# A change to a kernel

A Trainium2 kernel in Tile for eight cores. Each change is traced through the code before it is run; then its result is given, and at the end why.

## The inputs

From the reference program:

~~~python
kernel_name = 'mk_seq_postln_d1_jaxref_r4_c0cd9e'
~~~

The reference program's inputs, by name, type and shape, before any split over the cores:

~~~text
L0_attn_x: bfloat16 [8, 512, 256]
L0_attn_w_qkv: bfloat16 [768, 256]
L0_attn_w_proj: bfloat16 [256, 256]
L0_attn_q_norm_w: bfloat16 [16]
L0_attn_k_norm_w: bfloat16 [16]
L0_ffn_norm_weight: bfloat16 [256]
L0_ffn_router_w: bfloat16 [8, 256]
L0_ffn_sw1: bfloat16 [256, 1024]
L0_ffn_sb1: bfloat16 [1024]
L0_ffn_sw2: bfloat16 [1024, 256]
L0_ffn_sb2: bfloat16 [256]
L0_ffn_ew1: bfloat16 [8, 256, 1024]
L0_ffn_eb1: bfloat16 [8, 1024]
L0_ffn_ew2: bfloat16 [8, 1024, 256]
L0_ffn_eb2: bfloat16 [8, 256]
~~~

## The kernel

This version passes the check below.

~~~python
import ml_dtypes
import numpy as np
from concourse import mybir, bass
from concourse.libnrt import PhysicalAddress, get_dma_mask_from_physical, logical_to_physical_core_id
BF = mybir.dt.bfloat16
F32 = mybir.dt.float32
U32 = mybir.dt.uint32
ACT = mybir.ActivationFunctionType
ALU = mybir.AluOpType
AX = mybir.AxisListType
T = 512
D = 256
NH = 16
HD = 16
H = 1024
E = 8
NT = 4
C = 96
NC = E * C // 128
def input_shard_spec():
    return {"L0_attn_x": (("core_a", "core_b", "hbm"), None, None)}
def _consts():
    eye = np.eye(128)
    perm = np.zeros((128, 128))
    for f in range(128):
        i = f % 16
        if i < 8:
            perm[f + 8, f] = 1.0
        else:
            perm[f - 8, f] = 1.0
    p = np.arange(128)
    bones = (p[:, None] // 16 == p[None, :] // 16).astype(np.float64)
    upper = np.triu(np.ones((128, 128)), k=1)
    ones = np.ones((128, 128))
    sel = np.zeros((128, 256))
    for f in range(128):
        sel[f % 16, f] = 1.0
        sel[(f + 8) % 16, 128 + f] = 1.0
    iota = np.broadcast_to(np.arange(1, C + 1), (128, C))
    cb = np.concatenate([eye, perm, bones, upper, ones, sel, iota], axis=1)
    freqs = 32.0 ** (-np.arange(0, HD, 2, dtype=np.float64) / HD)
    ang = freqs[(p % 16) % 8][:, None] * np.arange(T)[None, :]
    cs = np.concatenate([np.cos(ang), np.sin(ang) * np.where(p % 16 < 8, -1.0, 1.0)[:, None]], axis=1)
    small = np.zeros((128, 16))
    small[:, 0] = 1e-6
    small[:, 1] = 1e-5
    small[:, 2] = 1e-13
    small[:, 3] = np.where((p // 16) % 2 == 0, 0.0, -30000.0)
    small[:, 4] = np.where((p // 16) % 2 == 1, 0.0, -30000.0)
    small[:, 8:16] = np.arange(8)[None, :]
    cf = np.concatenate([small, eye], axis=1)
    bf = ml_dtypes.bfloat16
    return cb.astype(bf), cs.astype(bf), np.ascontiguousarray(cf.astype(np.float32))
def kernel(tc, ins, outs):
    nc = tc.nc
    cb, cs, cf = _consts()
    cb_d = nc.inline_tensor(cb, name="const_b")
    cs_d = nc.inline_tensor(cs, name="const_cs")
    cf_d = nc.inline_tensor(cf, name="const_f")
    with tc.sbuf_pool(name="cst", bufs=1) as cst, tc.sbuf_pool(name="wk", bufs=2) as wk, tc.sbuf_pool(name="pp", bufs=4) as pp, tc.sbuf_pool(name="hp", bufs=6) as hp:
        body(nc, tc, ins, outs[0], (cb_d, cs_d, cf_d), cst, wk, pp, hp)
def drain(g):
    for _ in g:
        pass
def wait(n):
    for _ in range(n):
        yield
def body(nc, tc, ins, out, consts, cst, wk, pp, hp):
    pid = nc.sync.partition_id()
    nc.scalar.preload_act_table_set("natural_log_exp_and_others")
    cb = cst.tile([128, 896 + C], BF, name="cb")
    cs = cst.tile([128, 2, T], BF, name="cs")
    cf = cst.tile([128, 144], F32, name="cf")
    x_sb = cst.tile([128, NT, D], BF, name="x_sb")
    wqkv = cst.tile([128, 6, D], BF, name="wqkv")
    wproj = cst.tile([128, 2, D], BF, name="wproj")
    wcol = cst.tile([16, 2], BF, name="wcol")
    nwb = cst.tile([128, D], BF, name="nwb")
    nc.scalar.dma_start(out=wqkv[:], in_=ins["L0_attn_w_qkv"].rearrange("(n p) d -> p n d", p=128))
    nc.sync.dma_start(out=cb[:], in_=consts[0][:])
    nc.sync.dma_start(out=x_sb[:], in_=ins["L0_attn_x"][0].rearrange("(n p) d -> p n d", p=128))
    nc.sync.dma_start(out=cf[:], in_=consts[2][:])
    nc.sync.dma_start(out=wcol[:, 0:1], in_=ins["L0_attn_q_norm_w"][:].unsqueeze(1))
    nc.sync.dma_start(out=wcol[:, 1:2], in_=ins["L0_attn_k_norm_w"][:].unsqueeze(1))
    nc.sync.dma_start(out=cs[:].rearrange("p a t -> p (a t)"), in_=consts[1][:])
    nc.sync.dma_start(out=wproj[:], in_=ins["L0_attn_w_proj"].rearrange("(n p) d -> p n d", p=128))
    nc.sync.dma_start(out=nwb[:], in_=ins["L0_ffn_norm_weight"][:].unsqueeze(0).broadcast_to([128, D]))
    rw = cst.tile([E, D], BF, name="rw")
    nc.sync.dma_start(out=rw[:], in_=ins["L0_ffn_router_w"][:, :])
    bias1 = cst.tile([72, 128], BF, name="bias1")
    nc.sync.dma_start(out=bias1[0:64, :], in_=ins["L0_ffn_eb1"].rearrange("e (b p) -> (e b) p", p=128))
    nc.sync.dma_start(out=bias1[64:72, :], in_=ins["L0_ffn_sb1"].rearrange("(b p) -> b p", p=128))
    b2 = cst.tile([E + 1, D], BF, name="b2")
    nc.sync.dma_start(out=b2[0:E, :], in_=ins["L0_ffn_eb2"][:, :])
    nc.sync.dma_start(out=b2[E:E + 1, :], in_=ins["L0_ffn_sb2"][:].unsqueeze(0))
    w1 = []
    w2 = []
    for e in range(E + 1):
        w1.append(cst.tile([128, 2, H], BF, name=f"w1_{e}"))
        w2.append(cst.tile([128, 8, D], BF, name=f"w2_{e}"))
    for e in [E] + list(range(E)):
        s2 = ins["L0_ffn_sw2"] if e == E else ins["L0_ffn_ew2"][e]
        nc.sync.dma_start(out=w2[e][:], in_=s2.rearrange("(k p) h -> p k h", p=128))
    for e in [E] + list(range(E)):
        s1 = ins["L0_ffn_sw1"] if e == E else ins["L0_ffn_ew1"][e]
        nc.sync.dma_start(out=w1[e][:], in_=s1.rearrange("(k p) h -> p k h", p=128))
    ident = cb[:, 0:128]
    perm = cb[:, 128:256]
    bones = cb[:, 256:384]
    upper = cb[:, 384:512]
    ones = cb[:, 512:640]
    iotac = cb[:, 896:896 + C]
    iota8 = cf[:, 8:16]
    ident32 = cf[:, 16:144]
    eps_qk = cf[:, 0:1]
    eps_ln = cf[:, 1:2]
    eps2 = cf[:, 1:3]
    warm = cst.tile([128, 512], BF, name="warm")
    nc.vector.memset(warm[:], 1.0)
    vaug = cst.tile([128, NT, NH, 17], BF, name="vaug")
    nc.gpsimd.memset(vaug[:, :, :, 16:17], 1.0)
    comb = cst.tile([128, NT, E + 1], BF, name="comb")
    nc.gpsimd.memset(comb[:, :, E:E + 1], 1.0)
    xT = cst.tile([128, 2, T], BF, name="xT")
    wT = cst.tile([128, 2, 8, 128], BF, name="wT")
    wvT = cst.tile([128, 2, D], BF, name="wvT")
    wpT = cst.tile([128, 2, D], BF, name="wpT")
    qP = [cst.tile([128, 2, T], BF, name=f"qP{i}") for i in range(2)]
    kP = [cst.tile([128, 2, T], BF, name=f"kP{i}") for i in range(2)]
    rwT = cst.tile([128, 2, E], F32, name="rwT")
    b1T = cst.tile([128, 72], F32, name="b1T")
    nb1T = cst.tile([128, 72], F32, name="nb1T")
    bsel = cst.tile([128, E + 1, 8 * (E + 1) + 1], BF, name="bsel")
    nc.gpsimd.memset(bsel[:], 0.0)
    b2c = cst.tile([E + 1, D], BF, name="b2c")
    hT = cst.tile([128, 2, T], BF, name="hT")
    hn = cst.tile([128, NT, D], BF, name="hn")
    x1 = cst.tile([128, NT, D], F32, name="x1")
    rr1 = cst.tile([128, NT, 2], F32, name="rr1")
    mv = cst.tile([128, NT, 2], F32, name="mv")
    M = cst.tile([128, NT, E], BF, name="M")
    Dm = [cst.tile([128, E * C], BF, name=f"Dm{t}") for t in range(NT)]
    DT = [cst.tile([128, NC, 128], BF, name=f"DT{t}") for t in range(NT)]
    cT = cst.tile([E + 1, T], BF, name="cT")
    hS = cst.tile([128, 8, T], BF, name="hS")
    xg = [cst.tile([128, 2, E, C], BF, name=f"xg{i}") for i in range(2)]
    eo = [cst.tile([128, NC, D], BF, name=f"eo{i}") for i in range(2)]
    mine = [cst.tile([128, D], BF, name=f"mine{t}") for t in range(NT)]
    every = [cst.tile([128, 8, D], BF, name=f"every{t}") for t in range(NT)]
    with tc.psum_pool(name="psG", bufs=2) as psG, tc.psum_pool(name="psF", bufs=1) as psF:
        def gtile(shape, dt):
            return psG.tile(shape, dt, name="g")
        pools = {"f": psF, "e": psF}
        nf = [0]
        free_g = []
        def ftile(shape, dt=F32, fixed=False):
            nf[0] += not fixed
            if pools["f"] is psF or nf[0] % 4 == 0:
                return psF.tile(shape, dt, name="f")
            if nf[0] % 4 == 2 and free_g:
                return psG.tile(shape, dt, name="g")
            return pools["f"].tile(shape, dt, name="f")
        def etile(shape, dt=F32):
            return pools["e"].tile(shape, dt, name="f" if pools["e"] is psF else "e")
        po_now = []
        in_attn = []
        def dummy(n=1):
            for _ in range(n):
                nc.tensor.matmul(po_now[0][:, 272:512], lhsT=ident, rhs=warm[:, 0:240], start=True, stop=True)
        def front(psS):
            p = gtile([128, 512], F32)
            for i in range(8):
                nc.tensor.matmul(p[:], lhsT=warm[:, 0:128], rhs=warm[:], start=True, stop=True)
            ws = psS.tile([128, 2, 8, 128], BF, name="s")
            order = (0, 2, 1, 3)
            for half in range(2):
                for k in range(2):
                    for c in range(2):
                        n = order[2 * half + c]
                        src = wqkv[:, n, k * 128:(k + 1) * 128]
                        nc.tensor.transpose(ws[:, k, 4 * half + 2 * c, :], src, ident)
                        nc.tensor.matmul(ws[:, k, 4 * half + 2 * c + 1, :], lhsT=src, rhs=perm, is_transpose=True, start=True, stop=True)
                if half == 0:
                    nc.vector.tensor_copy(wT[:, :, 0:4, :], ws[:, :, 0:4, :])
                    for k in range(2):
                        p = ftile([128, T], BF)
                        for t in range(NT):
                            nc.tensor.transpose(p[:, t * 128:(t + 1) * 128], x_sb[:, t, k * 128:(k + 1) * 128], ident)
                        (nc.vector.tensor_copy if k else nc.scalar.copy)(xT[:, k, :], p[:])
                else:
                    nc.scalar.copy(wT[:, :, 4:8, :], ws[:, :, 4:8, :])
            p = gtile([128, 2, 2], F32)
            nc.tensor.matmul(p[:, 0, :], lhsT=cb[0:16, 640:768], rhs=wcol[:], start=True, stop=True)
            nc.tensor.matmul(p[:, 1, :], lhsT=cb[0:16, 768:896], rhs=wcol[:], start=True, stop=True)
            wf = cst.tile([128, 2, 2], F32, name="wf")
            nc.vector.tensor_copy(wf[:], p[:])
            dst = [(qP, 0, 0), (kP, 0, 1), (qP, 1, 0), (kP, 1, 1)]
            def vpart():
                p = gtile([128, 2, D], BF)
                for k in range(2):
                    for n in range(2):
                        nc.tensor.transpose(p[:, k, n * 128:(n + 1) * 128], wqkv[:, 4 + n, k * 128:(k + 1) * 128], ident)
                nc.vector.tensor_copy(wvT[:], p[:])
            def project(c):
                s = psS.tile([128, 2, 512], F32, name="s")
                for r in range(2):
                    for k in range(2):
                        nc.tensor.matmul(s[:, r, :], lhsT=wT[:, k, 2 * c + r, :], rhs=xT[:, k, :], start=(k == 0), stop=(k == 1))
                sq = wk.tile([128, 512], BF, name="sq")
                nc.scalar.activation(sq[:], s[:, 0, :], ACT.Square)
                return s, sq
            def values(t):
                pv = gtile([128, D], F32)
                for k in range(2):
                    nc.tensor.matmul(pv[:], lhsT=xT[:, k, t * 128:(t + 1) * 128], rhs=wvT[:, k, :], start=(k == 0), stop=(k == 1))
                nc.vector.tensor_copy(vaug[:, t, :, 0:16], pv[:].rearrange("p (h d) -> p h d", d=HD))
            def rotate(c, s, sq):
                outp, oc, wi = dst[c]
                pss = ftile([128, 512])
                nc.tensor.matmul(pss[:], lhsT=bones, rhs=sq[:], start=True, stop=True)
                ln = wk.tile([128, 512], F32, name="ln", bufs=1)
                nc.scalar.activation(ln[:], pss[:], ACT.Ln, bias=eps_qk, scale=1.0 / HD)
                rs = wk.tile([128, 2, 512], BF, name="rs")
                for par in range(2):
                    nc.scalar.activation(rs[:, par, :], ln[:], ACT.Exp, bias=cf[:, 3 + par:4 + par], scale=-0.5)
                t1 = wk.tile([128, 512], BF, name="t1")
                t2 = wk.tile([128, 512], BF, name="t2", bufs=1)
                nc.vector.scalar_tensor_tensor(t1[:], s[:, 0, :], wf[:, 0, wi:wi + 1], cs[:, 0, :], ALU.mult, ALU.mult)
                nc.vector.scalar_tensor_tensor(t2[:], s[:, 1, :], wf[:, 1, wi:wi + 1], cs[:, 1, :], ALU.mult, ALU.mult)
                nc.vector.tensor_tensor(t1[:], t1[:], t2[:], ALU.add)
                for par in range(2):
                    nc.vector.tensor_tensor(outp[par][:, oc, :], t1[:], rs[:, par, :], ALU.mult)
            pr = [project(0)]
            vpart()
            for c in range(4):
                if c < 3:
                    pr.append(project(c + 1))
                dummy(4)
                rotate(c, *pr[c])
                dummy(4)
                values(c)
                dummy(12 if c == 3 else 2)
        def small_weights():
            p = gtile([128, 2, D], BF)
            for k in range(2):
                for n in range(2):
                    nc.tensor.transpose(p[:, k, n * 128:(n + 1) * 128], wproj[:, n, k * 128:(k + 1) * 128], ident)
            nc.vector.tensor_copy(wpT[:], p[:])
            p = gtile([128, 2 * E + 72], BF)
            for k in range(2):
                nc.tensor.transpose(p[:, k * E:(k + 1) * E], rw[:, k * 128:(k + 1) * 128], ident[0:E, 0:E])
            nc.tensor.transpose(p[:, 2 * E:2 * E + 72], bias1[:], ident[0:72, 0:72])
            nc.vector.tensor_copy(b1T[:], p[:, 2 * E:2 * E + 72])
            nc.vector.tensor_scalar(nb1T[:], p[:, 2 * E:2 * E + 72], -1.0, None, ALU.mult)
            nc.vector.tensor_copy(bsel[:, :, 0:8 * (E + 1):E + 1], p[:, 2 * E:2 * E + 72].rearrange("p (e b) -> p e b", b=8))
            nc.vector.tensor_scalar(rwT[:].rearrange("p k e -> p (k e)"), p[:, 0:2 * E], -1.0, None, ALU.mult)
        ats = {}
        po_of = {}
        def steps_of(qt):
            nb = qt + 1
            if nb == 1:
                return [[[8 * c + 2 * j + par for c in range(2) for par in range(2)] for j in (j0, j0 + 2)] for j0 in range(2)]
            if nb == 2:
                return [[[8 * c + 2 * j + par for par in range(2)] for j in (j0, j0 + 2)] for c in range(2) for j0 in range(2)]
            return [[[8 * c + 2 * j + par] for j in (j0, j0 + 2)] for c in range(2) for j0 in range(2) for par in range(2)]
        def scores(qt, heads):
            qs = slice(qt * 128, (qt + 1) * 128)
            nb = qt + 1
            npk = len(heads[0])
            s = psS.tile([128, 2, 512], F32, name="s")
            P = pp.tile([128, 2, 4, 128], BF, name="P")
            for gi in range(npk):
                for kb in range(nb):
                    for bank in range(2):
                        i, c = heads[bank][gi] % 8, heads[bank][gi] // 8
                        j, par = i // 2, i % 2
                        b = gi * nb + kb
                        nc.tensor.matmul(s[:, bank, b * 128:(b + 1) * 128], lhsT=kP[par][32 * j:32 * j + 32, c, kb * 128:(kb + 1) * 128],
                                         rhs=qP[par][32 * j:32 * j + 32, c, qs], start=True, stop=True)
            w = npk * nb
            nc.scalar.activation(P[:, :, 0:w, :], s[:, :, 0:w * 128].rearrange("p a (b q) -> p a b q", q=128), ACT.Exp, scale=0.25)
            blk = P[:, :, qt:w:nb, :] if npk > 1 else P[:, :, qt, :]
            nc.gpsimd.affine_select(blk, blk, pattern=[[0, 2], [0, npk], [1, 128]] if npk > 1 else [[0, 2], [1, 128]], compare_op=ALU.is_ge, fill=0.0, base=0, channel_multiplier=-1)
            return P
        def pv(qt, heads, P, last):
            nb = qt + 1
            if qt not in po_of:
                po_of[qt] = po_now[0] = psO.tile([128, 512], F32, name="po")
            po = po_of[qt][:, 0:272].rearrange("p (h d) -> p h d", d=17)
            for bank in range(2):
                for gi, h in enumerate(heads[bank]):
                    for kb in range(nb):
                        nc.tensor.matmul(po[:, h, :], lhsT=P[:, bank, gi * nb + kb, :], rhs=vaug[:, kb, h, :], start=(kb == 0), stop=(kb == nb - 1))
            if last:
                with tc.high_priority():
                    rden = wk.tile([128, NH], F32, name="rden")
                    nc.vector.reciprocal(rden[:], po[:, :, 16])
                    at = wk.tile([128, NH, HD], BF, name="at")
                    nc.vector.tensor_tensor(at[:], po[:, :, 0:16], rden[:].unsqueeze(2).broadcast_to([128, NH, HD]), ALU.mult)
                ats[qt] = at
        def post(g, gaps):
            t0 = 2 * g
            tt = slice(t0, t0 + 2)
            ps = slice(g * 256, (g + 1) * 256)
            yield from wait(gaps[0])
            pt = gtile([128, 2, 2, 128], BF)
            for t in range(2):
                atf = ats[t0 + t][:].rearrange("p h d -> p (h d)")
                for k in range(2):
                    nc.tensor.transpose(pt[:, k, t, :], atf[:, k * 128:(k + 1) * 128], ident)
            aT = wk.tile([128, 2, 2, 128], BF, name="aT", bufs=1)
            (nc.scalar.copy if g else nc.vector.tensor_copy)(aT[:], pt[:])
            yield from wait(gaps[1])
            py = gtile([128, 2, D], F32)
            for t in range(2):
                for k in range(2):
                    nc.tensor.matmul(py[:, t, :], lhsT=aT[:, k, t, :], rhs=wpT[:, k, :], start=(k == 0), stop=(k == 1))
            y = x1[:, tt, :]
            nc.vector.tensor_tensor(y, py[:], x_sb[:, tt, :], ALU.add)
            st = wk.tile([128, 2, 6], F32, name="st")
            for t in range(2):
                nc.vector.bn_stats(st[:, t, :], y[:, t, :])
            for t in range(2):
                nc.vector.bn_aggr(mv[:, t0 + t, :], st[:, t, :])
            ve = wk.tile([128, 2, 2], F32, name="ve")
            nc.vector.tensor_tensor(ve[:], eps2.unsqueeze(1).broadcast_to([128, 2, 2]), mv[:, tt, 1:2].broadcast_to([128, 2, 2]), ALU.add)
            nc.scalar.activation(ve[:], ve[:], ACT.Ln)
            nc.scalar.activation(rr1[:, tt, :], ve[:], ACT.Exp, scale=-0.5)
            hf = wk.tile([128, 2, D], F32, name="hf", bufs=1)
            for t in range(2):
                nc.vector.scalar_tensor_tensor(hf[:, t, :], y[:, t, :], mv[:, t0 + t, 0:1], nwb[:], ALU.subtract, ALU.mult)
            yield from wait(gaps[2])
            pt = gtile([128, 2, 2, 128], F32)
            for t in range(2):
                for k in range(2):
                    nc.tensor.transpose(pt[:, k, t, :], hf[:, t, k * 128:(k + 1) * 128], ident32)
            h32 = wk.tile([128, 2, 2, 128], F32, name="h32", bufs=1)
            (nc.scalar.copy if g else nc.vector.tensor_copy)(h32[:], pt[:])
            for t in range(2):
                nc.vector.tensor_scalar(hn[:, t0 + t, :], hf[:, t, :], rr1[:, t0 + t, 1:2], None, ALU.mult)
            yield from wait(gaps[3])
            pl = gtile([128, 2, E], F32)
            for t in range(2):
                for k in range(2):
                    nc.tensor.matmul(pl[:, t, :], lhsT=h32[:, k, t, :], rhs=rwT[:, k, :], start=(k == 0), stop=(k == 1))
            pr = wk.tile([128, 2, E], F32, name="pr", bufs=1)
            for t in range(2):
                nc.scalar.activation(pr[:, t, :], pl[:, t, :], ACT.Exp, scale=rr1[:, t0 + t, 1:2])
            nc.vector.tensor_scalar(pr[:], pr[:], 1.0, None, ALU.add)
            nc.vector.reciprocal(pr[:], pr[:])
            m8 = wk.tile([128, 2, 8], F32, name="m8")
            i8 = wk.tile([128, 2, 8], U32, name="i8")
            for t in range(2):
                nc.vector.max(m8[:, t, :], pr[:, t, :])
            for t in range(2):
                nc.vector.max_index(i8[:, t, :], m8[:, t, :], pr[:, t, :])
            fi = wk.tile([128, 2, 2], F32, name="fi")
            nc.vector.tensor_copy(fi[:], i8[:, :, 0:2])
            oh = wk.tile([128, 2, 2, E], BF, name="oh", bufs=1)
            nc.vector.tensor_tensor(oh[:], iota8.unsqueeze(1).unsqueeze(1).broadcast_to([128, 2, 2, E]), fi[:].unsqueeze(3).broadcast_to([128, 2, 2, E]), ALU.is_equal)
            nc.vector.tensor_tensor(M[:, tt, :], oh[:, :, 0, :], oh[:, :, 1, :], ALU.add)
            pt = gtile([128, 2, 2, 128], BF)
            for t in range(2):
                for k in range(2):
                    nc.tensor.transpose(pt[:, k, t, :], hn[:, t0 + t, k * 128:(k + 1) * 128], ident)
            nc.scalar.copy(hT[:, :, ps], pt[:].rearrange("p k t q -> p k (t q)"))
            yield from wait(gaps[4])
            yield "routed"
            pc = gtile([128, 2, E], F32)
            nc.tensor.matmul(pc[:, 0, :], lhsT=upper, rhs=M[:, t0, :], start=True, stop=True)
            nc.tensor.matmul(pc[:, 1, :], lhsT=ones, rhs=M[:, t0, :], start=True, stop=False)
            nc.tensor.matmul(pc[:, 1, :], lhsT=upper, rhs=M[:, t0 + 1, :], start=False, stop=True)
            ps1 = wk.tile([128, 2, E], BF, name="ps1")
            nc.vector.scalar_tensor_tensor(ps1[:], pc[:], 1.0, M[:, tt, :], ALU.add, ALU.mult)
            for t in range(2):
                nc.vector.tensor_tensor(Dm[t0 + t][:].rearrange("p (e c) -> p e c", c=C), iotac.unsqueeze(1).broadcast_to([128, E, C]),
                                        ps1[:, t, :].unsqueeze(2).broadcast_to([128, E, C]), ALU.is_equal)
            sm = wk.tile([128, 2, 1], F32, name="sm")
            nc.vector.scalar_tensor_tensor(sm[:], m8[:, :, 0:1], 1e-6, m8[:, :, 1:2], ALU.add, ALU.add)
            nc.vector.reciprocal(sm[:], sm[:])
            nc.vector.tensor_tensor(pr[:], pr[:], sm[:].broadcast_to([128, 2, E]), ALU.mult)
            nc.vector.tensor_tensor(comb[:, tt, 0:E], M[:, tt, :], pr[:], ALU.mult)
        Dw = [cst.tile([128, E * C], BF, name=f"Dw{t}") for t in range(2)]
        def weigh(g):
            for t in range(2):
                nc.gpsimd.tensor_tensor(Dw[t][:].rearrange("p (e c) -> p e c", c=C), Dm[2 * g + t][:].rearrange("p (e c) -> p e c", c=C),
                                        comb[:, 2 * g + t, 0:E].unsqueeze(2).broadcast_to([128, E, C]), ALU.mult)
            for t in (2 * g, 2 * g + 1):
                nc.gpsimd.tensor_scalar(x1[:, t, :], x1[:, t, :], mv[:, t, 0:1], rr1[:, t, 0:1], ALU.subtract, ALU.mult)
        def slot_major(g):
            p = gtile([E + 1, 256], BF)
            for t in range(2):
                nc.tensor.transpose(p[:, t * 128:(t + 1) * 128], comb[:, 2 * g + t, :], ident)
            nc.scalar.copy(cT[:, g * 256:(g + 1) * 256], p[:])
            for t in range(2):
                pt = gtile([128, NC, 128], BF)
                for i in range(NC):
                    nc.tensor.transpose(pt[:, i, :], Dw[t][:, i * 128:(i + 1) * 128], ident)
                (nc.scalar.copy if t else nc.vector.tensor_copy)(DT[2 * g + t][:], pt[:])
                yield
        def relu_bias(o, p, b, n):
            with tc.high_priority():
                nc.vector.tensor_tensor(o, p, nb1T[:, b:b + n].unsqueeze(2).broadcast_to([128, n, p.shape[2]]), ALU.max)
        def relu(o, p, b, n):
            for i in range(n):
                with tc.high_priority():
                    nc.scalar.activation(o[:, i, :], p[:, i, :], ACT.Relu, bias=b1T[:, b + i:b + i + 1])
        HS, HE = 0, 3
        def correction():
            p = ftile([E + 1, D], fixed=True)
            flat = bsel[:].rearrange("p e x -> p (e x)")
            todo = [(e, hb) for e in [E] + list(range(E)) for hb in range(HS if e == E else HE, 8)]
            for i, (e, hb) in enumerate(todo):
                o = e * (8 * (E + 1)) + hb * (E + 1)
                nc.tensor.matmul(p[:], lhsT=flat[:, o:o + E + 1], rhs=w2[e][:, hb, :], start=(i == 0), stop=(i == len(todo) - 1))
                yield
            nc.vector.tensor_tensor(b2c[:], p[:], b2[:], ALU.add)
        def shared(g):
            ps = slice(g * 256, (g + 1) * 256)
            for h0 in range(0, 8, 2):
                p = ftile([128, 2, 256])
                for hb in (h0, h0 + 1):
                    for k in range(2):
                        nc.tensor.matmul(p[:, hb - h0, :], lhsT=w1[E][:, k, hb * 128:(hb + 1) * 128], rhs=hT[:, k, ps], start=(k == 0), stop=(k == 1))
                (relu_bias if h0 >= HS else relu)(hS[:, h0:h0 + 2, ps], p, 64 + h0, 2)
                yield
        def dispatch(g):
            for k in range(2):
                for o, n in ((0, 512), (512, 256)):
                    p = ftile([128, n])
                    for t in (2 * g, 2 * g + 1):
                        nc.tensor.matmul(p[:], lhsT=hn[:, t, k * 128:(k + 1) * 128], rhs=Dm[t][:, o:o + n], start=(t % 2 == 0), stop=(t % 2 == 1))
                    with tc.high_priority():
                        (nc.vector.tensor_copy if o else nc.scalar.copy)(xg[g][:, k].rearrange("p e c -> p (e c)")[:, o:o + n], p[:])
                    yield
        def experts(g):
            hid = []
            def fc2(q):
                sets = [((1, 32, 64, 0, 0), (2, 0, 64, 0, 64)), ((0, 0, 64, 1, 0), (3, 32, 64, 2, 64)),
                        ((0, 64, 32, 1, 64), (1, 0, 32, 1, 96), (2, 64, 32, 2, 0), (3, 0, 32, 2, 32))]
                pt = {}
                for si, pieces in enumerate(sets):
                    for hb in range(8):
                        for j, c0, n, ch, pp0 in pieces:
                            if ch not in pt:
                                pt[ch] = etile([128, D])
                            nc.tensor.matmul(pt[ch][pp0:pp0 + n, :], lhsT=hid[4 * q + j][:, hb, c0:c0 + n], rhs=w2[4 * q + j][:, hb, :], start=(hb == 0), stop=(hb == 7))
                    if si == 0:
                        with tc.high_priority():
                            nc.vector.tensor_copy(eo[g][:, 3 * q + 1, :], pt[0][:])
                    yield
                with tc.high_priority():
                    nc.scalar.copy(eo[g][:, 3 * q, :], pt[1][:])
                    nc.vector.tensor_copy(eo[g][:, 3 * q + 2, :], pt[2][:])
                yield
            for e in range(E):
                hid.append(hp.tile([128, 8, C], BF, name="hid"))
                for h0, h1 in ((0, HE), (HE, 8)):
                    p = ftile([128, h1 - h0, C])
                    for hb in range(h0, h1):
                        for k in range(2):
                            nc.tensor.matmul(p[:, hb - h0, :], lhsT=w1[e][:, k, hb * 128:(hb + 1) * 128], rhs=xg[g][:, k, e, :], start=(k == 0), stop=(k == 1))
                    (relu_bias if h0 else relu)(hid[e][:, h0:h1, :], p, e * 8 + h0, h1 - h0)
                    yield
                if e == 4:
                    yield from fc2(0)
            yield from fc2(1)
        def combine(g):
            for t in (2 * g, 2 * g + 1):
                qs = slice(t * 128, (t + 1) * 128)
                p = etile([128, D])
                for hb in range(8):
                    nc.tensor.matmul(p[:], lhsT=hS[:, hb, qs], rhs=w2[E][:, hb, :], start=(hb == 0), stop=False)
                nc.tensor.matmul(p[:], lhsT=cT[:, qs], rhs=b2c[:], start=False, stop=False)
                yield
                for i in range(NC):
                    nc.tensor.matmul(p[:], lhsT=DT[t][:, i, :], rhs=eo[g][:, i, :], start=False, stop=(i == NC - 1))
                y = wk.tile([128, D], F32, name="y2")
                nc.vector.tensor_tensor(y[:], p[:], x1[:, t, :], ALU.add)
                st = wk.tile([128, 6], F32, name="st2")
                nc.vector.bn_stats(st[:], y[:])
                m2 = wk.tile([128, 2], F32, name="m2")
                nc.vector.bn_aggr(m2[:], st[:])
                rr = wk.tile([128, 2], F32, name="rr2")
                nc.scalar.activation(rr[:, 0:1], m2[:, 1:2], ACT.Ln, bias=eps_ln)
                nc.scalar.activation(rr[:, 1:2], rr[:, 0:1], ACT.Exp, scale=-0.5)
                nc.vector.tensor_scalar(mine[t][:], y[:], m2[:, 0:1], rr[:, 1:2], ALU.subtract, ALU.mult)
                yield
        def ffn(g):
            yield from shared(g)
            yield from dispatch(g)
            for i, u in enumerate(experts(g)):
                if i == 4:
                    weigh(g)
                yield
            yield from slot_major(g)
            yield from combine(g)
        fa, fb = ffn(0), ffn(1)
        posts = [post(0, (1, 1, 3, 2, 3, 0, 4)), post(1, (2, 1, 7, 3, 6, 0, 8))]
        routed = set()
        live = []
        done = object()
        fill = correction()
        def slot(n_ffn):
            for g in list(live):
                r = next(posts[g], "done")
                if r == "routed":
                    routed.add(g)
                    if g == 0:
                        drain(fill)
                        dummy(6)
                elif r == "done":
                    live.remove(g)
            if 0 in routed:
                for _ in range(n_ffn):
                    next(fa, None)
                if in_attn:
                    dummy(2)
            else:
                for _ in range(3):
                    if next(fill, done) is done:
                        dummy()
        pe_order = tc.manual_schedule(engines={mybir.EngineType.PE, mybir.EngineType.Pool})
        pe_order.__enter__()
        with tc.psum_pool(name="psS", bufs=2) as psS, tc.psum_pool(name="psO", bufs=1) as psO:
            in_attn.append(True)
            po_now.append(psO.tile([128, 512], F32, name="po"))
            po_of[0] = po_now[0]
            front(psS)
            steps = [(qt, h) for qt in range(NT) for h in steps_of(qt)]
            pend = []
            def flush():
                qt, h, P = pend.pop(0)
                last = h == steps_of(qt)[-1]
                pv(qt, h, P, last)
                if last and qt % 2:
                    live.append(qt // 2)
            for n, (qt, h) in enumerate(steps):
                pend.append((qt, h, scores(qt, h)))
                if n == 1:
                    small_weights()
                if len(pend) > 2:
                    flush()
                if n > 1:
                    slot(1)
                else:
                    dummy(5)
            while pend:
                flush()
                slot(1)
        with tc.psum_pool(name="psF2", bufs=2) as psF2, tc.psum_pool(name="psE", bufs=3) as psE:
            pools["f"], pools["e"] = psF2, psE
            in_attn.clear()
            while live:
                slot(1)
            drain(fa)
            free_g.append(True)
            drain(fb)
            pe_order.__exit__(None, None, None)
            with tc.collective(replica_groups=[list(range(8))], shared_outs=[v[:] for v in every], sems=NT) as cc:
                for arm in tc.SwitchCoreId([mybir.EngineType.Pool], n=256):
                    node = arm.node_id_4
                    r = arm.logical % 8
                    base = arm.logical - r
                    phys = [logical_to_physical_core_id(base + i, node, trn_type="TRN2") for i in range(8)]
                    root = PhysicalAddress.from_phys(phys[0], node_id=node)
                    for t in range(NT):
                        cc.remote_dma(every[t][:, r, :], mine[t][:], remote_sem=cc.sems[t], pid=root.pnc, routing_id=root.rid,
                                      dma_engine_mask=get_dma_mask_from_physical(phys[r], phys[0]))
                    if r == 0:
                        tot = sum(bin(get_dma_mask_from_physical(q, phys[0])).count("1") for q in phys)
                        for t in range(NT):
                            cc.wait_inc(cc.sems[t], tot, acquire=[every[t][:]])
            for t in range(NT):
                with tc.If(pid < 1):
                    nc.sync.dma_start(out=out[:, t * 128:(t + 1) * 128, :].rearrange("r p d -> p r d"), in_=every[t][:])
~~~

## The check

Each version is built for the chip and then run in the instruction-level simulator with its race detector on. The run must end, and the outputs must be finite and agree with the reference within bounds. A version can fail by a data race, a semaphore race, a deadlock, NaN or inf, wrong values, a read of memory that it has not written, or a refusal by the build. The simulator fills memory that was never written with NaN and refuses most reads of bytes that still belong to an earlier tile. Tile gives a tile its slot at its first write; tiles of one tag take their slots in the order in which the code first writes them, while other ready work may be reordered; a deadlock over slots is found when the kernel is built. The race detector takes semaphore waits and drains, with what follows from them, as order. Queue order serves between TensorE's matmuls and transposes, except in the row-tile case below; on another engine it does not order a compute instruction's write after an earlier compute instruction's read, whatever the distance. It also counts as data races, when nothing orders them, two engines on one PSUM bank and 32-partition quadrant, reads included; two matmuls from different row tiles of one tiling mode into one bank and quadrant; and two Pool instructions in which different Q7 cores both read or both write the same 16 partitions, the cores being counted from each operand's start partition. A wait on an engine's compute instruction covers its earlier compute instructions. Most reads of SBUF or PSUM bytes last written under another tensor's name are refused, padding included.

## Change 1, to the kernel above

~~~diff
--- before.py
+++ after.py
@@ -163,10 +163,15 @@
         def etile(shape, dt=F32):
             return pools["e"].tile(shape, dt, name="f" if pools["e"] is psF else "e")
         po_now = []
+        done = object()
         in_attn = []
         def dummy(n=1):
             for _ in range(n):
                 nc.tensor.matmul(po_now[0][:, 272:512], lhsT=ident, rhs=warm[:, 0:240], start=True, stop=True)
+        def filler(n, corr=True):
+            for _ in range(n):
+                if not corr or next(fill, done) is done:
+                    dummy()
         def front(psS):
             p = gtile([128, 512], F32)
             for i in range(8):
@@ -235,25 +240,28 @@
             for c in range(4):
                 if c < 3:
                     pr.append(project(c + 1))
-                dummy(4)
+                if c == 1:
+                    bias_weights()
+                filler(4, c > 1)
                 rotate(c, *pr[c])
-                dummy(4)
+                filler(4, c > 1)
                 values(c)
-                dummy(12 if c == 3 else 2)
-        def small_weights():
+                filler(12 if c == 3 else 2, False)
+        def bias_weights():
+            p = gtile([128, 2 * E + 72], BF)
+            for k in range(2):
+                nc.tensor.transpose(p[:, k * E:(k + 1) * E], rw[:, k * 128:(k + 1) * 128], ident[0:E, 0:E])
+            nc.tensor.transpose(p[:, 2 * E:2 * E + 72], bias1[:], ident[0:72, 0:72])
+            nc.vector.tensor_copy(b1T[:], p[:, 2 * E:2 * E + 72])
+            nc.vector.tensor_scalar(rwT[:].rearrange("p k e -> p (k e)"), p[:, 0:2 * E], -1.0, None, ALU.mult)
+            nc.gpsimd.tensor_copy(bsel[:, :, 0:8 * (E + 1):E + 1], b1T[:].rearrange("p (e b) -> p e b", b=8))
+            nc.gpsimd.tensor_scalar(nb1T[:], b1T[:], -1.0, None, ALU.mult)
+        def proj_weights():
             p = gtile([128, 2, D], BF)
             for k in range(2):
                 for n in range(2):
                     nc.tensor.transpose(p[:, k, n * 128:(n + 1) * 128], wproj[:, n, k * 128:(k + 1) * 128], ident)
             nc.vector.tensor_copy(wpT[:], p[:])
-            p = gtile([128, 2 * E + 72], BF)
-            for k in range(2):
-                nc.tensor.transpose(p[:, k * E:(k + 1) * E], rw[:, k * 128:(k + 1) * 128], ident[0:E, 0:E])
-            nc.tensor.transpose(p[:, 2 * E:2 * E + 72], bias1[:], ident[0:72, 0:72])
-            nc.vector.tensor_copy(b1T[:], p[:, 2 * E:2 * E + 72])
-            nc.vector.tensor_scalar(nb1T[:], p[:, 2 * E:2 * E + 72], -1.0, None, ALU.mult)
-            nc.vector.tensor_copy(bsel[:, :, 0:8 * (E + 1):E + 1], p[:, 2 * E:2 * E + 72].rearrange("p (e b) -> p e b", b=8))
-            nc.vector.tensor_scalar(rwT[:].rearrange("p k e -> p (k e)"), p[:, 0:2 * E], -1.0, None, ALU.mult)
         ats = {}
         po_of = {}
         def steps_of(qt):
@@ -438,21 +446,18 @@
             def fc2(q):
                 sets = [((1, 32, 64, 0, 0), (2, 0, 64, 0, 64)), ((0, 0, 64, 1, 0), (3, 32, 64, 2, 64)),
                         ((0, 64, 32, 1, 64), (1, 0, 32, 1, 96), (2, 64, 32, 2, 0), (3, 0, 32, 2, 32))]
-                pt = {}
                 for si, pieces in enumerate(sets):
+                    if si < 2:
+                        p = etile([128, 1 + si, D])
                     for hb in range(8):
                         for j, c0, n, ch, pp0 in pieces:
-                            if ch not in pt:
-                                pt[ch] = etile([128, D])
-                            nc.tensor.matmul(pt[ch][pp0:pp0 + n, :], lhsT=hid[4 * q + j][:, hb, c0:c0 + n], rhs=w2[4 * q + j][:, hb, :], start=(hb == 0), stop=(hb == 7))
-                    if si == 0:
-                        with tc.high_priority():
-                            nc.vector.tensor_copy(eo[g][:, 3 * q + 1, :], pt[0][:])
+                            nc.tensor.matmul(p[pp0:pp0 + n, ch // 2, :], lhsT=hid[4 * q + j][:, hb, c0:c0 + n], rhs=w2[4 * q + j][:, hb, :], start=(hb == 0), stop=(hb == 7))
+                    with tc.high_priority():
+                        if si == 0:
+                            nc.vector.tensor_copy(eo[g][:, 3 * q + 1, :], p[:, 0, :])
+                        elif si == 2:
+                            nc.scalar.copy(eo[g][:, 3 * q:3 * q + 3:2, :], p[:])
                     yield
-                with tc.high_priority():
-                    nc.scalar.copy(eo[g][:, 3 * q, :], pt[1][:])
-                    nc.vector.tensor_copy(eo[g][:, 3 * q + 2, :], pt[2][:])
-                yield
             for e in range(E):
                 hid.append(hp.tile([128, 8, C], BF, name="hid"))
                 for h0, h1 in ((0, HE), (HE, 8)):
@@ -499,8 +504,6 @@
         posts = [post(0, (1, 1, 3, 2, 3, 0, 4)), post(1, (2, 1, 7, 3, 6, 0, 8))]
         routed = set()
         live = []
-        done = object()
-        fill = correction()
         def slot(n_ffn):
             for g in list(live):
                 r = next(posts[g], "done")
@@ -514,14 +517,11 @@
             if 0 in routed:
                 for _ in range(n_ffn):
                     next(fa, None)
-                if in_attn:
-                    dummy(2)
             else:
-                for _ in range(3):
-                    if next(fill, done) is done:
-                        dummy()
+                filler(2)
         pe_order = tc.manual_schedule(engines={mybir.EngineType.PE, mybir.EngineType.Pool})
         pe_order.__enter__()
+        fill = correction()
         with tc.psum_pool(name="psS", bufs=2) as psS, tc.psum_pool(name="psO", bufs=1) as psO:
             in_attn.append(True)
             po_now.append(psO.tile([128, 512], F32, name="po"))
@@ -538,17 +538,17 @@
             for n, (qt, h) in enumerate(steps):
                 pend.append((qt, h, scores(qt, h)))
                 if n == 1:
-                    small_weights()
+                    proj_weights()
                 if len(pend) > 2:
                     flush()
                 if n > 1:
                     slot(1)
                 else:
-                    dummy(5)
+                    dummy(4)
             while pend:
                 flush()
                 slot(1)
-        with tc.psum_pool(name="psF2", bufs=2) as psF2, tc.psum_pool(name="psE", bufs=3) as psE:
+        with tc.psum_pool(name="psF2", bufs=3) as psF2, tc.psum_pool(name="psE", bufs=2) as psE:
             pools["f"], pools["e"] = psF2, psE
             in_attn.clear()
             while live:
~~~

### Trace

1. The diff in its order.
 - `done` moves up; new `filler(n, corr)` advances `fill` and issues a `dummy()` where `corr` is false or the generator is spent.
 - `front`, loop over `c`: `bias_weights()` at `c == 1`; `dummy(4)` becomes `filler(4, c > 1)` before and after `rotate`; the last call never advances `fill`.
 - `small_weights` splits into `bias_weights` (`g` tile, `b1T`, `rwT`, and `bsel`, `nb1T` now on Pool from `b1T`) and `proj_weights` (`wpT`).
 - `fc2`: the `pt` dict becomes one tile per set, `[128, 1, D]` and then `[128, 2, D]`, with one ScalarE copy for chunks 0 and 2.
 - `done` and `fill = correction()` leave their old place; `slot` calls `filler(2)`; `fill` is created after `pe_order.__enter__()`.
 - `proj_weights()` at `n == 1`; `dummy(5)` becomes `dummy(4)`.
 - `psF2` goes from 2 to 3 buffers, `psE` from 3 to 2.

2. Names. `filler` and `front` close over `fill` and `done`. Both are bound before `front(psS)` is called, since `fill = correction()` precedes the attention block. `bias_weights` is defined after `front` within `body`, also before the call. No unbound name.

3. `bias_weights`. The `g` tile is `[128, 88]` BF, one bank. VectorE reads PSUM for `b1T` and `rwT`; Pool reads only `b1T`, in SBUF, which suits the rule of the Trainium skill's PSUM page that GpSimd cannot touch PSUM. `bsel` was zeroed by `nc.gpsimd.memset(bsel[:], 0.0)`, and the strided write has 72 targets: `0:72:9` gives 8 columns over 9 rows, matching the `(e b)` view. `b1T` is written before both Pool reads in code order, so Tile supplies the wait. The values are the same bf16 numbers, carried through F32. This place closes.

4. PSUM budget. During attention: `psG` 2 banks, `psF` 1, `psS` tile `[128, 2, 512]` F32 is 4 KiB, so 2 x 2 = 4 banks, `psO` 1. The sum is 8, all of them. Afterwards: 2 + 1 + 3 + 2 = 8. Both fit. `psF` has exactly one slot, for all tiles named `f`.

5. `fc2` in one bank. The two-chunk tile is 2 x 256 x 4 = 2048 bytes, one bank. Could one group's `start` wipe another's bits? In set 1 chunk 1 takes partitions 0-63 (quadrants 0, 1) and chunk 2 takes 64-127 (quadrants 2, 3). In set 2 chunk 1 takes 64-95 and 96-127, and chunk 2 takes 0-31 and 32-63. Within a set each quadrant has a single open group; set 2's `start` at `hb == 0` clears bits of groups that ended in set 1, and the PSUM page says data stays. `ch // 2` maps 0, 1, 2 to 0, 0, 1, and `3*q:3*q+3:2` selects `3q` and `3q+2`. The destinations are correct. The tile stays held from set 1 to set 2, with only fc2 matmuls of the same generator between them. With `psE` at 2 buffers, set 0's tile is released by its copy. Closed.

6. Now the moved `fill`. Which tile does it hold? The first `next(fill)` runs `p = ftile([E + 1, D], fixed=True)`. At that time `pools["f"] is psF`, so `psF.tile(shape, dt, name="f")` results. `todo` has 8 entries for the shared expert and 8 x 5 for the others, 48 in all. Each `next` issues one matmul into `p` and yields; the only reader, `nc.vector.tensor_tensor(b2c[:], p[:], b2[:], ALU.add)`, comes after the 48th.

7. Running `front`'s loop by hand.
 - `c = 0`: `filler(4, False)` gives four dummies; `rotate(0)` takes `pss` from `psF`, read by `ln`, released.
 - `c = 1`: `bias_weights()`, dummies again, `rotate(1)` takes and releases the slot in the same way.
 - `c = 2`: `filler(4, True)` issues correction matmuls 1 to 4. The first write gives `p` the only `f` slot, once `pss` of `c = 1` is free. Then `rotate(2)` does `pss = ftile([128, 512])`, again `psF`, name `f`, and its matmul with `lhsT=bones` needs that slot.

8. Can `pss` of `c = 2` get a slot? `p` is released only after the `b2c` add, which needs matmuls 5 to 48. Those are issued in code after the `pss` matmul: four in the second filler of `c = 2`, eight around `rotate(3)`, the rest from `slot` via `filler(2)` or `drain(fill)`. Does anything let them overtake on TensorE? `pe_order = tc.manual_schedule(engines={mybir.EngineType.PE, ...})` is entered before `front`, so PE instructions keep the code's order. The `pss` matmul stands fifth after the generator's start and blocks the queue behind it.

9. Is there another slot to escape to? In `ftile`, the condition `pools["f"] is psF` is true throughout attention, so neither `psG` nor `psF2` is chosen. `psF` was opened with `bufs=1`. Are the shapes or tags different? Both calls pass `name="f"`, hence one tag. No escape exists.

10. Did the earlier arrangement overlap these? There `fill` was first advanced in `slot`, which runs from `n = 2`, after all four `rotate` calls; and `drain(fill)` runs at `"routed"`, before `fa` takes any `f` tile. So the generator held the slot alone. The change removes that separation for `c = 2` and `c = 3`.

11. Weighing. The weights, the Pool operands, the shared bank in `fc2` and the bank totals all close. The slot cycle does not: `pss` at `c = 2` waits for the release of correction's `p`, and that release waits for matmuls behind `pss` in the fixed PE order. It depends on no timing and is met while the kernel is being scheduled, before any value can be computed. A deadlock found at build time is the forecast.

Verdict before the run: it deadlocks (chance of passing: 3 in 100).

### Result

The version deadlocked.

~~~text
concourse.bass_interp.DeadlockException: Deadlock detected!
Tile f_383 (needed by I-384, InstMatmult from kernel.py::225) is waiting for a slot of tag 'f' (without tag= or offset=, a tile's tag is its name) of pool 'psF' (bufs=1); all of that tag's slots are held by f_378.
If the tiles on a line above must be live at the same time, raise bufs= for their tag or give some of them another tag.
Core 0, ins I-386, InstActivation from kernel.py::227 deadlocked waiting for instruction I-384, InstMatmult from kernel.py::225 to complete in instruction I-386
Core 0, ins I-388, InstActivation from kernel.py::230 deadlocked waiting for instruction I-386, InstActivation from kernel.py::227 to complete in instruction I-388
Core 0, ins I-389, InstActivation from kernel.py::230 deadlocked waiting for instruction I-386, InstActivation from kernel.py::227 to complete in instruction I-389
Core 0, ins I-395, InstTensorTensor from kernel.py::237 deadlocked waiting for instruction I-388, InstActivation from kernel.py::230 to complete in instruction I-395
Core 0, ins I-396, InstTensorTensor from kernel.py::237 deadlocked waiting for instruction I-389, InstActivation from kernel.py::230 to complete in instruction I-396
Core 0, ins I-397, InstMatmult from kernel.py::423 deadlocked waiting for instruction I-384, InstMatmult from kernel.py::225 to start in instruction I-397
Core 0, ins I-398, InstMatmult from kernel.py::423 deadlocked waiting for instruction I-397, InstMatmult from kernel.py::423 to start in instruction I-398
Core 0, ins I-399, InstMatmult from kernel.py::423 deadlocked waiting for instruction I-398, InstMatmult from kernel.py::423 to start in instruction I-399
Core 0, ins I-402, InstMatmult from kernel.py::220 deadlocked waiting for instruction I-400, InstMatmult from
~~~

## Trying a fix

Steps 6 to 10 found this. Tile f_378 is the correction's accumulator, f_383 the `pss` of `c = 2`, and I-384 its `bones` matmul, which blocks the correction matmul I-397. The message is cut afterwards. Moving `pss` to `psG` leaves the early correction its slot.

~~~diff
--- before.py
+++ after.py
@@ -222,5 +222,5 @@
             def rotate(c, s, sq):
                 outp, oc, wi = dst[c]
-                pss = ftile([128, 512])
+                pss = gtile([128, 512], F32)
                 nc.tensor.matmul(pss[:], lhsT=bones, rhs=sq[:], start=True, stop=True)
                 ln = wk.tile([128, 512], F32, name="ln", bufs=1)
~~~

The correction then holds the only `f` slot alone: the `xT` transposes precede it, and `fa` starts after `drain(fill)`. `pss` fills one bank, and `psG` has two; each `g` tile is freed by copies or an `Ln` that need no later matmul. The total stays eight banks. Four fewer `ftile` calls leave `nf[0] % 4` unchanged afterwards. The remaining risk is a fault in the shared `fc2` bank, whose open groups sit in separate quadrants. Chance of passing: 90 in 100.

The patched version passed the check.

The pass confirms that the correction keeps `psF` to itself and that no second fault was hidden. The patched version was not run on a chip. The patch cures the fault and keeps the early correction; it gives up slot room, since `pss` now takes turns in `psG` with the weight and `values` tiles. "each `g` tile is freed by copies or an `Ln`" is false: the warm-up tile in `front` has no reader, and some `g` tiles are freed by other operations, such as `py` by an add and `pl` by an `Exp`. None of these needs a later matmul either.

## Why change 1 failed

The rule that decides it: a tile keeps its slot until its last use, here the `b2c` add, and an engine whose order is fixed cannot pass a matmul that waits for a slot. The first half comes from Tile's slot allocation, the second from `tc.manual_schedule`. Before the change, `fill` was first advanced in `slot`, from `n == 2`, after the last `rotate`, so the two tiles were never live together.

On a chip. The build stops while the instructions are being ordered, so no program exists and nothing reaches a chip.

The trace in hindsight. The forecast of a deadlock was right. Step 8 decided it, resting on steps 6 and 7, and these hold. Recounting gives 8 + 8 x 5 = 48 correction matmuls, 4 before `pss` of `c = 2` and 44 after it. The bank sums are 2 + 1 + 4 + 1 = 8 and 2 + 1 + 3 + 2 = 8.

Two slips change nothing: step 1 says one tile per set, but the three sets of `fc2` use two tiles, as step 5 has it; and step 2 says that `front` closes over `fill` and `done`, which it reaches only through `filler`.

Step 9 looks for an escape only inside `ftile`, and there it is right. The patched version calls `gtile` instead. It keeps the correction matmuls in `front`, the Pool work of `bias_weights`, the shared bank in `fc2` and the pool sizes, and passes the check.

To carry over. When a generator that holds a pool tile across yields is advanced from a new place, list every tile of that tag first written between its first and last step. With one slot and a fixed engine order, any such tile whose matmul stands before the generator's last one deadlocks.
